# A change to a kernel

A Trainium2 kernel in raw Bass. Each change is traced through the code before it is run; then its result is given, and at the end why.

## The inputs

The reference program's inputs, by name, type and shape:

~~~text
x: float32 [8, 256, 320]
ctx_2048: float32 [8, 256, 512]
fside_S_0: float32 [256]
L0_xattn_Wq: float32 [320, 320]
L0_xattn_Wk: float32 [320, 512]
L0_xattn_Wv: float32 [320, 512]
L0_xattn_Wk_ip: float32 [320, 512]
L0_xattn_Wv_ip: float32 [320, 512]
L0_xattn_Wo: float32 [320, 320]
L0_xattn_bo: float32 [320]
L1_xattn_W_q: float32 [320, 320]
L1_xattn_W_k: float32 [512, 320]
L1_xattn_W_v: float32 [512, 320]
L1_xattn_W_k_ip: float32 [512, 320]
L1_xattn_W_v_ip: float32 [512, 320]
L1_xattn_W_out: float32 [320, 320]
L1_xattn_b_out: float32 [320]
~~~

## The kernel

This version passes the check below. Parts that the changes do not touch are left out, as marked.

~~~python
from contextlib import ExitStack
import numpy as np
import concourse.bass as bass
from concourse import mybir
F32 = mybir.dt.float32
F32R = mybir.dt.float32r
ALU = mybir.AluOpType
ACT = mybir.ActivationFunctionType
AX = mybir.AxisListType.X
B, S, C, E, H, D = 8, 256, 320, 512, 20, 16
U = 2 * B
TXT0 = 77
TXT1 = 252
NIP = 4
KC = 3
# ... lines 16 to 23 stand in the diff
VW = H * VS + 10
CHUNK = (128, 128, 64)
PARTS = ((0, 1), (2,))
JOBS = (("Qa", "Qb", "Kt", "Ka", "Kb", "KT", "V0", "V1", "V2"),
        ("Qa", "Qb", "Ka", "Kb", "V1", "V2", "G0", "G1"))
LOWS = (("Qa", "Qb", "Ka", "Kb", "KT"), ("Qa", "Qb", "Ka", "Kb", "G0", "G1"))
SIZE = {"Qa": 16, "Qb": 8, "Kt": 12, "KT": 3, "Ka": 24, "Kb": 12, "V0": 12, "V1": 12, "V2": 12, "G0": 12, "G1": 12}
# ... lines 31 to 39 stand in the diff
    before = 9 * u if u <= B else 9 * B + 8 * (u - B)
    return before + JOBS[lay(u)].index(job) + 1
def low_no(u, job):
    before = 5 * u if u <= B else 5 * B + 6 * (u - B)
# ... lines 44 to 54 left out
def plan(u, j):
    L, q = lay(u) if u >= 0 else 0, u * NP + j
    pace = () if u + 2 >= U else FIRST if u < 0 else PACE[lay(u + 2)]
    pieces = []
    if pace:
        before = sum(pace[:j])
        for n in thirds(pace[j]):
# ... lines 62 to 64 left out
                ends += SIZE[job]
                if before < ends <= before + n:
                    done.append(job)
            before += n
# ... lines 69 to 90 stand in the diff
    if u >= 1 and u <= B:
        if j in (1, 2):
            out += [("ot", u - 1, j - 1)]
        if j in (4, 5):
            out += [("op", u - 1, j - 4)]
    if u > B and folded(u - 1):
# ... lines 97 to 100 left out
        out += [("mix", u - 1, n) for n in {2: (0,), 3: (1, 2), 4: (3, 4), 5: (5, 6)}.get(j, ())]
# ... lines 102 to 131 left out
class Once:
    def __init__(self, engine):
        self.engine, self.met = engine, {}
    def wait_ge(self, sem, value):
        if value > self.met.get(id(sem), 0):
            self.met[id(sem)] = value
            self.engine.wait_ge(sem, value)
def build(nc, xT, cT, cipT, fs, Wq0, Wk0, Wv0, Wki0, Wvi0, Wo0, bo0,
          Wq1, Wk1, Wv1, Wki1, Wvi1, Wo1, bo1, ident_d, ind_d, hm_d, outT):
    with ExitStack() as ctx:
        def sb(name, shape, dt=F32):
            return ctx.enter_context(nc.sbuf_tensor(name, shape, dt))
        def ps(name):
            return ctx.enter_context(nc.psum_tensor(name, [128, 512], F32))
        def sem(name):
            return ctx.enter_context(nc.semaphore(name))
# ... lines 148 to 156 left out
        wk = sb("wk", [128, 2, EC, C], F32R)
        wv = sb("wv", [128, 2, EC, C], F32R)
        bo = [sb(f"bo{l}", [128, KC]) for l in range(2)]
        ident = sb("ident", [128, 128])
        ones = sb("ones", [128, 128])
# ... lines 162 to 168 stand in the diff
        khi = sb("khi", [128, KC, S], F32R)
        klo = sb("klo", [128, KC, S], F32R)
        VX_all = sb("VX", [128, 3 * VW])
        VX = [VX_all[:, VW * i:VW * i + VW] for i in range(3)]
        TI = VX_all[:, 0:4 * C].rearrange("p (r c n) -> p r c n", r=2, c=2)
        VY = [sb(f"VY{i}", [128, 2, VW]) for i in range(3)]
        VXh = [v[:, 0:H * VS].rearrange("p (h r) -> p h r", r=VS) for v in VX]
        VYh = [v[:, :, 0:H * VS].rearrange("p c (h r) -> p c h r", r=VS) for v in VY]
        P = sb("P", [128, PR, 2, 2 * S])
        Y = sb("Y", [128, PR, 2, 2 * S])
        kt = sb("kt", [128, C])
        vip = kt[96:128, :]
        y21 = sb("y21", [128, 32])
        ln2 = sb("ln2", [128, 1])
        flat = lambda a: a[:, :, :, :].rearrange("p a b c -> p (a b c)")
        G = [flat(wk)[:, 0:896], flat(wk)[:, 896:1792], flat(wv)[:, 0:896]]
        PH = [[flat(wv)[:, 896 + 512 * i:896 + 512 * i + 512] for i in range(2)], [flat(w)[:, at:at + 512] for w, at in ((wv, 1920), (wk, 1792))]]
        Vs = [sb(f"Vs{i}", [128, 512]) for i in range(2)]
        O2 = sb("O2", [128, 2, 2, C])
        O = [O2[:, i] for i in range(2)]
        rs = sb("rs", [128, 4, 4])
        ta = sb("ta", [128, 2, 64])
        tb = sb("tb", [128, 2, 64])
        ahi = sb("ahi", [128, KC, S], F32R)
        alo = sb("alo", [128, 2, S], F32R)
        m_sb = sb("m_sb", [128, 2, 2 * H])
        mhi = sb("mhi", [2 * H, S], F32R)
        mlo = sb("mlo", [2 * H, S], F32R)
# ... lines 197 to 212 left out
        rn = sb("rn", [128, 2, H])
        t1 = sb("t1", [128, 2, H, NIP])
        ex = sb("ex", [128, 2, H, NIP])
        mx = sb("mx", [128, 2, H])
# ... lines 217 to 226 left out
        sq1, sk1 = stage(Y, 0, KC), stage(Y, KC * C, EC)
        sv1 = stage(Y, 0, KC), stage(Y, (KC + EC) * C, 1)
# ... lines 229 to 231 left out
        qd = [[nc.dram_tensor(f"q{p}d{u}", shape, F32, kind="Internal").ap()
               for p, shape in enumerate(((2, 3, 128, S), (1, 3, 64, S)))] for u in range(U)]
        kd = [[nc.dram_tensor(f"k{p}d{u}", shape, F32, kind="Internal").ap()
               for p, shape in enumerate(((2, 3, 128, S), (1, 3, 64, S)))] for u in range(U)]
        vipd = nc.dram_tensor("vipd", (B, NIP * C), F32, kind="Internal").ap()
        x1d = nc.dram_tensor("x1d", (C, B * S), F32, kind="Internal").ap()
        pe_mx, pe_sc, pe_gp, pe_pv, pe_bg = (sem(f"pe_{n}") for n in ("mx", "sc", "gp", "pv", "bg"))
        pe_nt, pe_sr, pe_ot, pe_wt, pe_op, pe_mb, pe_ip = (
            sem(f"pe_{n}") for n in ("nt", "sr", "ot", "wt", "op", "mb", "ip"))
        ac_x, ac_c, ac_exp, ac_ph, ac_bg, ac_vs, ac_sr, ac_ot, ac_wt, ac_ex, ac_mb, ac_w, ac_set, ac_ip = (
# ... lines 242 to 248 stand in the diff
        l_c = sem("l_c")
        l_w = {n: sem(f"l_w_{n}") for n in ("ident", "q0", "k0", "ki0", "v0", "vi0", "o0", "q1", "k1", "v1", "o1", "ip1", "const")}
        l_ind = {u: sem(f"l_ind{u}") for u in (0, 1, 8, 9)}
        l_q, l_k = sem("l_q"), sem("l_k")
        l_ld = [[sem(f"l_ld{i}{m}") for m in range(KC)] for i in range(2)]
        l_m = [sem(f"l_m{i}") for i in range(2)]
        l_out, l_vip, l_vb, l_hm = sem("l_out"), sem("l_vip"), sem("l_vb"), sem("l_hm")
# ... lines 256 to 262 stand in the diff
            return l_ld[u % 2][m], 64 * (u // 2 + 1)
        held = {}
        left = {}
        bank_of = {}
        def projected(u, job):
            return bank_of["bg", u, job]
        def tensor_program(_):
            pe = Once(nc.tensor)
            mm = nc.tensor.matmul
            at = {}
            clock = [0]
            def freed(what):
                kind, a = what[0], what[1]
                if kind == "mx":
                    pe.wait_ge(dv_mx, a + 1)
# ... lines 278 to 283 left out
                elif kind == "sc":
                    pe.wait_ge(ac_exp, 2 * a + what[2] + 1)
                elif kind == "gp":
                    pe.wait_ge(dv_y, 2 * (a - B * NP) + what[2] + 1)
# ... lines 288 to 305 left out
            def take(*what):
                bank = min((b for b in pool if id(b) not in held), key=lambda b: at.get(id(b), 0))
                if id(bank) in left:
                    freed(left[id(bank)])
                left[id(bank)] = what
                held[id(bank)] = True
                bank_of[what] = bank
                return bank
            def give(bank):
                clock[0] += 1
                at[id(bank)] = clock[0]
                del held[id(bank)]
            def chain(out, pairs, signal=None):
                for n, (l, r) in enumerate(pairs):
                    made = mm(out, l, r, start=(n == 0), stop=(n == len(pairs) - 1))
# ... lines 321 to 334 left out
            def prepare(u):
                L = lay(u)
# ... lines 337 to 360 left out
                if L == 0:
# ... lines 362 to 364 left out
                    for m in range(KC):
                        made = nc.tensor.transpose(bank[0:CHUNK[m], 78 * m:78 * m + TXT0],
                                                   kt[0:TXT0, 128 * m:128 * m + CHUNK[m]], ident[0:TXT0, 0:TXT0])
                        if m == KC - 1:
                            made.then_inc(pe_bg, 1)
                        yield
                    give(bank)
                for job, ch, w in (("V0", 0, wv), ("V1", 0, wvi), ("V2", 1, wvi))[L:]:
                    bank = take("bg", u, job)
                    if L:
                        pe.wait_ge(lo_w["v1"], 2)
                    else:
                        pe.wait_ge(lo_w["v0" if job == "V0" else "vi0"], 1)
                    ts = slice(128 * ch, 128 * ch + 128)
                    yield from chain(bank[:, 0:C], [(c, v) for v, c in pairs512(w, slice(0, C), ts)], pe_bg)
                    give(bank)
                for ch in range(2 * L):
                    bank = take("bg", u, f"G{ch}")
                    ts = slice(128 * ch, 128 * ch + 128)
                    pairs = []
                    for k in range(EC):
# ... lines 386 to 401 stand in the diff
                pe.wait_ge(dv_mx, (u + 1) * H)
                pe.wait_ge(l_w["ident"], 16)
                for sc in range(2):
                    made = nc.tensor.transpose(bank[0:R, sc * 128:sc * 128 + 128], m_sb[:, sc, 0:R], ident[:, :])
                made.then_inc(pe_sr, 1)
                give(bank)
            def scores(q):
                u, j = divmod(q, NP)
                i = u % 2
# ... lines 411 to 420 stand in the diff
                i, k = u % 3, q - B * NP
                ph = PH[q % HR]
                bank = take("gp", q, dst)
                pe.wait_ge(ac_ph, 2 * k + 2)
                pe.wait_ge(ac_bg, job_no(u, "G1"))
                pe.wait_ge(dv_bg, low_no(u, "G1"))
                jobs = ((0, 0), (512, 0), (256, 1), (640, 1)) if dst == 0 else ((128, 0), (384, 1), (768, 1))
                for n, (col, src) in enumerate(jobs):
                    made = mm(bank[:, :], G[i][:, col:col + 128], ph[src], start=(n == 0), stop=(n == len(jobs) - 1))
                made.then_inc(pe_gp, 1)
                give(bank)
            def weigh(u, g):
                L, i = lay(u), u % 3
                last = u * NP + 2 * g + 1
                pe.wait_ge(ac_exp, 2 * last + 2)
                pe.wait_ge(ac_bg, job_no(u, "V2"))
                pe.wait_ge(dv_set, 2)
                if L == 0:
# ... lines 439 to 442 left out
                hs = [(j, 4 * g + j, (last - 1 + j // 2) % PR, slice(j % 2 * S, j % 2 * S + S)) for j in range(4)]
                if L == 0:
                    for j, h, p, ss in hs:
                        mm(pPV[32 * j:32 * j + 32, 0:S], VX[i][0:TXT0, VS * h:VS * h + 32],
                           P[0:TXT0, p, 0, ss], start=True, stop=True, tile_position=(0, 32 * j))
                    for ch in range(2):
                        for j, h, p, ss in hs:
                            made = mm(pPV[32 * j:32 * j + 32, S:2 * S], VY[i][:, ch, VS * h:VS * h + 32], P[:, p, ch, ss],
                                      start=(ch == 0), stop=(ch == 1), tile_position=(0, 32 * j))
                else:
# ... lines 453 to 456 left out
                    pe.wait_ge(dv_y, 2 * (last - B * NP) + 2)
                    for ch in range(2):
                        for j, h, p, ss in hs:
                            made = mm(pPV[32 * j:32 * j + 32, 0:S], y21[:, :], Y[:, p, ch, ss],
                                      start=False, stop=(ch == 1), tile_position=(0, 32 * j))
                made.then_inc(pe_pv, 1)
            def values_back(u, g):
# ... lines 464 to 466 left out
                for t in range(nt):
                    made = nc.tensor.transpose(bank[:, 128 * t:128 * t + 128], Vs[k][:, 128 * t:128 * t + 128], ident[:, :])
                made.then_inc(pe_nt, 1)
                give(bank)
            def attention_back(u, part):
# ... lines 472 to 476 left out
                if part == 0:
                    for k in range(2):
                        for sc in range(2):
                            made = nc.tensor.transpose(bank[:, k * S + sc * 128:k * S + sc * 128 + 128],
                                                       O[i][:, sc, 128 * k:128 * k + 128], ident[:, :])
                else:
                    for sc in range(2):
                        made = nc.tensor.transpose(bank[0:64, sc * 128:sc * 128 + 128], O[i][:, sc, 256:320], ident[:, :])
                made.then_inc(pe_ot, 1)
                give(bank)
            def image_weights_back(u):
                bank = take("wt", u)
                pe.wait_ge(dv_wt, u - B + 1)
                for sc in range(2):
                    made = nc.tensor.transpose(bank[0:H * NIP, sc * 128:sc * 128 + 128],
# ... lines 492 to 494 left out
            def output(u, part):
                L = lay(u)
# ... lines 497 to 503 left out
                for n, m in enumerate(PARTS[part]):
                    M = CHUNK[m]
                    pairs = pairs320(wo, 128 * m, M, ahi, alo)
                    for k, (l, r) in enumerate(pairs):
                        made = mm(bank[0:M, n * S:n * S + S], l, r, start=(k == 0), stop=(k == len(pairs) - 1 and u != U - 2))
                    if u == U - 2:
                        made = mm(bank[0:M, n * S:n * S + S], Mb[:, m * 128:m * 128 + M], wT[:, :], start=False, stop=True)
# ... lines 511 to 525 left out
            def image_values(u):
# ... lines 527 to 529 left out
                pairs = []
# ... lines 531 to 536 left out
            def image_tokens():
                for i, w in enumerate((wki1, wvi1)):
# ... lines 539 to 541 left out
                    for m in range(KC):
                        M = CHUNK[m]
                        for k in range(EC):
                            made = mm(bank[0:M, 32 * m:32 * m + 32], w[:, k, m * 128:m * 128 + M], cip[:, k, :],
                                      start=(k == 0), stop=(k == EC - 1))
                    made.then_inc(pe_ip, 1)
                    give(bank)
                bank = take("ip", 2)
                pe.wait_ge(dv_set, 3)
                for k in range(EC):
                    made = mm(bank[:, 0:32], ones[:, :], csq[:, k, :], start=(k == 0), stop=(k == EC - 1))
                made.then_inc(pe_ip, 1)
                give(bank)
                bank = take("ip", 3)
                for k in range(EC):
                    made = mm(bank[0:B * NIP, 0:C], cip[:, k, :], wvi1[:, k, :], start=(k == 0), stop=(k == EC - 1))
                made.then_inc(pe_ip, 1)
                give(bank)
            def repeat(n):
                bank = take("idle", n)
                for _ in range(n):
                    mm(bank[:, :], wki[:, 0, 0, 0:128], wki[:, 0, 1:3, 0:256], start=True, stop=True)
                give(bank)
            for _ in prepare(0):
                pass
            repeat(30)
            for u in range(-1, U):
                ahead = prepare(u + 2) if u + 2 < U else iter(())
# ... lines 570 to 576 stand in the diff
                        elif what == "shift":
                            shift_rows(*a)
                        elif what == "quad":
                            quad(*a)
                        elif what == "weigh":
                            weigh(*a)
                        elif what == "scores":
                            scores(*a)
# ... lines 585 to 607 left out
        def two(bank, M, n):
            return bank[0:M, 0:n * S].rearrange("p (c s) -> p c s", s=S)
        def job_parts(job):
            chunks = PARTS[0 if job[1] == "a" else 1]
            return CHUNK[chunks[0]], slice(chunks[0], chunks[-1] + 1), len(chunks)
        def store(engine, dma, u, job, part, planes, dram, signal):
            for tile, z, lows in planes:
                engine.wait_ge(ac_bg, job_no(u, job))
                if lows:
                    engine.wait_ge(dv_bg, low_no(u, job))
# ... lines 618 to 621 left out
        def store_queries(engine, dma, u, part):
            store(engine, dma, u, "Qb" if part else "Qa", part, ((qhi, 0, 0), (qhi, 2, 0), (qlo, 1, 1)), qd[u], l_q)
        def store_keys(engine, dma, u, part):
            job = "KT" if lay(u) == 0 else "Kb" if part else "Ka"
# ... lines 626 to 661 stand in the diff
            def copy(out, src):
                return act(out, src, ACT.Copy)
            def split_x(u):
                ac.wait_ge(l_x, 32 * (u + 1))
# ... lines 666 to 676 left out
            def split_w(W, src, landed, ks=slice(None)):
                ac.wait_ge(*landed)
                copy(W[:, 0, ks], src).then_inc(ac_w, 1)
            def projection(u, job):
                L, b, i = lay(u), u % B, u % 3
                bank = projected(u, job)
                ac.wait_ge(pe_bg, job_no(u, job))
                if job[0] == "Q":
                    M, cs, n = job_parts(job)
                    ac.wait_ge(l_q, 96 * u)
                    copy(qhi[0:M, cs, :], two(bank, M, n)).then_inc(ac_bg, 1)
# ... lines 688 to 695 left out
                elif job[0] == "K":
                    M, cs, n = job_parts(job)
                    src = two(bank, M, n)
                    ac.wait_ge(l_k, 96 * u)
                    if L == 0:
                        copy(khi[0:M, cs, TXT0:S], src[:, :, TXT0:S]).then_inc(ac_bg, 1)
                    else:
                        ac.wait_ge(ac_ip, 1)
                        copy(khi[0:M, cs, TXT1:S], kip[0:M, cs, NIP * b:NIP * b + NIP])
                        copy(khi[0:M, cs, 0:TXT1], src[:, :, 0:TXT1]).then_inc(ac_bg, 1)
                elif job[0] == "V":
                    src = bank[:, 0:C].rearrange("p (h d) -> p h d", d=D)
                    ac.wait_ge(dv_set, 2)
                    ac.wait_ge(pe_pv, NG * (u - 2))
                    if job == "V0":
                        copy(VXh[i][0:TXT0, :, 0:D], src[0:TXT0]).then_inc(ac_bg, 1)
                    elif job == "V1" and L == 0:
                        copy(VYh[i][64:128, 0, :, 0:D], src[64:128]).then_inc(ac_bg, 1)
                    else:
                        copy(VYh[i][:, int(job[1]) - 1, :, 0:D], src).then_inc(ac_bg, 1)
                else:
                    ch = int(job[1])
                    ac.wait_ge(pe_gp, 2 * NP * (u - B - 2))
                    ac.wait_ge(pe_bg, job_no(B - 1, "V2"))
                    copy(G[i][:, 256 * ch:256 * ch + 256], bank[:, 0:S]).then_inc(ac_bg, 1)
            def shift_rows(u):
                R = 2 * H if lay(u) == 0 else H
                ac.wait_ge(pe_sr, u + 1)
                if u:
                    ac.wait_ge(*rows_landed(u - 1))
                copy(mhi[0:R, :], bank_of["sr", u][0:R, 0:S]).then_inc(ac_sr, 1)
                if u < B:
                    rows_out(ac, nc.scalar.dma_start, u, ROWS_HI)
            def rounded_weights(q):
                k = q - B * NP
                for ch in range(2):
                    ac.wait_ge(pe_sc, 2 * q + ch + 1)
                    ac.wait_ge(pe_gp, 2 * (k - HR) + 2)
                    ac.wait_ge(po_y, 2 * (k - HR) + 2)
                    ac.wait_ge(pe_bg, job_no(B - 1, "V2"))
                    act(PH[q % HR][ch], bank_of["sc", q, ch][:, :], ACT.Exp, scale=0.25).then_inc(ac_ph, 1)
            def weights(q):
                twice = {"bias": ln2[:, 0:1]} if q >= B * NP else {}
                for ch in range(2):
                    ac.wait_ge(pe_sc, 2 * q + ch + 1)
                    ac.wait_ge(pe_pv, (q - PR) // 2 + 1)
                    ac.wait_ge(lo_w["ki0"], 1)
                    ac.wait_ge(lo_w["v0"], 1)
                    ac.wait_ge(dv_set, 1)
                    act(P[:, q % PR, ch, :], bank_of["sc", q, ch][:, :], ACT.Exp, scale=0.25, **twice).then_inc(ac_exp, 1)
            def evacuate(u, g):
                n = u * NG + g
                w = 2 * S if u < B else S
                ac.wait_ge(pe_pv, n + 1)
                ac.wait_ge(pe_nt, n - 1)
                copy(Vs[n % 2][:, 0:w], pPV[:, 0:w]).then_inc(ac_vs, 1)
            def attention_back(u, part):
                bank = bank_of["ot", u, part]
                ac.wait_ge(pe_ot, 2 * u + part + 1)
                ac.wait_ge(pe_op, 2 * u)
                if part == 0:
                    copy(ahi[:, 0:2, :], two(bank, 128, 2)).then_inc(ac_ot, 1)
                else:
                    copy(ahi[0:64, 2, :], bank[0:64, 0:S]).then_inc(ac_ot, 1)
            def image_weights(u):
                ac.wait_ge(dv_f, 2 * (u - B) + 2)
                act(ex[:, :, :, :], t1[:, :, :, :], ACT.Exp, scale=0.25).then_inc(ac_ex, 1)
            def image_tokens():
# ... lines 764 to 771 left out
                copy(vip, bank_of["ip", 3][0:B * NIP, 0:C]).then_inc(ac_ip, 1)
            def image_weights_back(u):
                ac.wait_ge(pe_wt, closing_no(u))
                ac.wait_ge(pe_op, 2 * u)
                ac.wait_ge(po_mix, U - 2 - B)
# ... lines 777 to 846 left out
        def vector_program(_):
            dv = Once(nc.vector)
            tt = nc.vector.tensor_tensor
            SUB, MUL, ADD = ALU.subtract, ALU.mult, ALU.add
# ... lines 851 to 858 left out
            def split_x(u):
                ks = (2,) if 0 < u < B + 2 else range(KC)
                for k in ks:
                    K = CHUNK[k]
# ... lines 863 to 876 left out
            def projection(u, job):
                L, b, i = lay(u), u % B, u % 3
# ... lines 879 to 887 left out
                elif job in ("Ka", "Kb"):
                    M, cs, n = job_parts(job)
                    src = two(bank, M, n)
                    if L == 0:
                        low(klo[0:M, cs, TXT0:S], src[:, :, TXT0:S], khi[0:M, cs, TXT0:S]).then_inc(dv_bg, 1)
                    else:
                        low(klo[0:M, cs, TXT1:S], kip[0:M, cs, NIP * b:NIP * b + NIP], khi[0:M, cs, TXT1:S])
                        low(klo[0:M, cs, 0:TXT1], src[:, :, 0:TXT1], khi[0:M, cs, 0:TXT1]).then_inc(dv_bg, 1)
                elif job == "V1" and L == 0:
                    dv.wait_ge(ac_bg, job_no(u, job))
                    nc.vector.memset(VYh[i][64:TXT0, 0, :, 0:D], 0.0).then_inc(dv_fix, 1)
                elif job[0] == "G":
                    ch = int(job[1])
                    hi = G[i][:, 256 * ch:256 * ch + 256]
                    n = 128 if ch == 0 else 256
                    lo = G[i][:, 512 + 128 * ch:512 + 128 * ch + n]
                    if ch == 0:
# ... lines 905 to 910 left out
                    copied = nc.vector.tensor_copy(VYh[i][:, ch, :, 16:20], bank[:, None, TXT1:S].to_broadcast([128, H, NIP]))
                    if u < B + 3:
                        then(copied)
                        settled()
                        nc.vector.memset(VYh[i][:, ch, :, 20:21], 1.0).then_inc(dv_vg, 1)
# ... lines 916 to 930 stand in the diff
                R = 2 * H if lay(u) == 0 else H
                dv.wait_ge(ac_sr, u + 1)
                if u:
                    dv.wait_ge(*rows_landed(u - 1))
                low(mlo[0:R, :], bank_of["sr", u][0:R, 0:S], mhi[0:R, :]).then_inc(dv_sr, 1)
            def quad(q, dst):
                k, p = q - B * NP, q % PR
                dv.wait_ge(pe_gp, 2 * k + dst + 1)
                dv.wait_ge(po_y, 2 * k + dst + 1)
                tt(Y[:, p, dst, :], bank_of["gp", q, dst][:, :], Y[:, p, dst, :], MUL).then_inc(dv_y, 1)
            def normalize(u, g):
                L, i, n = lay(u), u % 2, u * NG + g
                nt, col = (4, 16) if L == 0 else (2, 20)
                bank = bank_of["nt", n]
# ... lines 945 to 947 left out
                dv.wait_ge(lo_w["vi0"], 1)
# ... lines 949 to 953 left out
                if L == 0:
                    rb = rs[:, :, :, None].to_broadcast([128, 4, 4, D])
                    tt(ta[:, :, :].rearrange("p c (j d) -> p c j d", j=4), v[:, 0:2, :, 0:D], rb[:, 0:2], MUL)
                    tt(tb[:, :, :].rearrange("p c (j d) -> p c j d", j=4), v[:, 2:4, :, 0:D], rb[:, 2:4], MUL).then_inc(dv_nb, 1)
# ... lines 958 to 970 left out
            def image_softmax(u):
                b, k = u % B, u - B
                bc = lambda a: a[:, :, :, None].to_broadcast([128, 2, H, NIP])
                pairs = lambda a: a[:, :, :, :].rearrange("p c h n -> p (c h) n")
# ... lines 975 to 1011 left out
            def output(u, part):
                L, b = lay(u), u % B
# ... lines 1014 to 1017 left out
                for n, m in enumerate(PARTS[part]):
                    M = CHUNK[m]
                    dst = xres[0:M, u % 2, m, :]
                    made = nc.vector.scalar_tensor_tensor(dst, bank[0:M, n * S:n * S + S], bo[L][0:M, m:m + 1], dst, ADD, ADD)
                made.then_inc(dv_op, 1)
            def last_output(u):
                dv.wait_ge(l_r[u % 2], 32 * (u // 2 + 1))
                for m in range(KC):
                    M = CHUNK[m]
# ... lines 1027 to 1038 left out
                nc.vector.tensor_scalar(nrm[:, :], bank_of["ip", 2][:, 0:32], 1e-24, None, ALU.max).then_inc(dv_ip, 1)
            def image_values(u):
# ... lines 1041 to 1050 left out
                for v, dst in ((vhi, bdh), (vlo, bdl)):
                    for k in range(KC):
                        K = CHUNK[k]
                        made = tt(dst[0:K, k], v[0:K, k, None, NIP * b:NIP * b + NIP].bitcast(F32).to_broadcast([K, H, NIP]),
                                  hmask[0:K, k, :, None].to_broadcast([K, H, NIP]), MUL)
                made.then_inc(dv_bd, 1)
# ... lines 1057 to 1060 left out
            nc.vector.memset(y21[:, 21:22], 1.0).then_inc(dv_set, 1)
# ... lines 1062 to 1068 left out
            dv.wait_ge(po_v, 6)
# ... lines 1070 to 1074 left out
            for i in range(3):
                made = nc.vector.memset(VYh[i][64:TXT0, 0, :, 16:17], 0.0)
            made.then_inc(dv_set, 1)
            for job in JOBS[0]:
                projection(0, job)
            split_x(1)
            for u in range(-1, U):
# ... lines 1082 to 1088 stand in the diff
                                split_w(wq, sq1, "q1", 7)
                        elif what == "shift":
                            shift_rows(*a)
                        elif what == "quad":
                            quad(*a)
# ... lines 1094 to 1121 left out
        def gpsimd_program(_):
            po = Once(nc.gpsimd)
            tt = nc.gpsimd.tensor_tensor
            SUB, ADD, MUL, POW = ALU.subtract, ALU.add, ALU.mult, ALU.pow
            def split_x(u):
                for k in range(2):
                    po.wait_ge(ac_x, 3 * u + k + 1)
                    tt(klo[:, k, :], xin[:, k, :], khi[:, k, :].bitcast(F32), SUB).then_inc(lo_x, 1)
            def split_c(u):
                for k in range(EC):
                    po.wait_ge(ac_c, 4 * u + k + 1)
                    tt(clo[:, k, :], c_sb[:, k, :], chi[:, k, :].bitcast(F32), SUB).then_inc(lo_c, 1)
            def split_w(W, src, name, number, ks=slice(None)):
                po.wait_ge(ac_w, number)
                if name[0] == "o":
                    tt(W[:, 1, 0:2], src[:, 0:2], W[:, 0, 0:2].bitcast(F32), SUB)
                    tt(W[0:64, 1, 2], src[0:64, 2], W[0:64, 0, 2].bitcast(F32), SUB).then_inc(lo_w[name], 1)
                else:
                    tt(W[:, 1, ks], src, W[:, 0, ks].bitcast(F32), SUB).then_inc(lo_w[name], 1)
            def weights(q):
                k, p = q - B * NP, q % PR
                for ch in range(2):
                    po.wait_ge(ac_exp, 2 * q + ch + 1)
                    po.wait_ge(ac_ph, 2 * k + ch + 1)
                    po.wait_ge(pe_pv, (q - PR) // 2 + 1)
                    po.wait_ge(lo_w["k1"], 1)
                    po.wait_ge(lo_w["v1"], 2)
                    tt(Y[:, p, ch, :], P[:, p, ch, :], PH[q % HR][ch].bitcast(F32), SUB).then_inc(po_y, 1)
            def image_step(u, n):
                heads = lambda a: a.rearrange("p c (h d) -> p c h d", d=D)
                k, token = u - B, (n + 1) // 2
                at = 0 if n == 0 else 1
                po.wait_ge(dv_wt, k + 1)
                po.wait_ge(l_vb, 16 * (k + 1))
                po.wait_ge(pe_pv, NG * B)
                po.wait_ge(dv_add, k)
                po.wait_ge(po_q, 6 * k + n)
                if n in (0, 1, 3, 5):
                    tt(heads(TI[:, at]), w4[:, :, :, token:token + 1].to_broadcast([128, 2, H, D]),
                       heads(VB[:, token, None, :].to_broadcast([128, 2, C])), MUL).then_inc(po_q, 1)
                else:
                    tt(TI[:, 0], TI[:, 0], TI[:, 1], ADD).then_inc(po_mix if n == 6 else po_q, 1)
            def norms(u, g):
                hs = slice(*norm_parts(u)[g])
                n = hs.stop - hs.start
                po.wait_ge(dv_n2, norms_no(u, g))
                po.wait_ge(dv_st, u - B)
# ... lines 1169 to 1185 stand in the diff
                for j in range(NP):
                    for what, *a in plan(u, j):
                        if what == "weights" and a[0] >= B * NP:
                            weights(*a)
                        elif what == "back" and a[0] >= B and a[1] in norm_parts(a[0]):
                            norms(*a)
                        elif what == "mix":
                            image_step(*a)
                        elif what == "ip":
                            po.wait_ge(dv_ip, 2)
                            tt(invip[:, :], nrm[:, :], mhalf[:, 0:B * NIP], POW).then_inc(po_ip, 1)
                        elif what == "x" and 0 < a[0] < B + 2:
                            split_x(*a)
                        elif what == "c" and low_c(a[0]):
# ... lines 1200 to 1210 stand in the diff
                    if u == B + 1 and j == 1:
                        split_w(wo, so1, "o1", 11)
            norms(U - 1, NG - 1)
        def sync_program(_):
            sp = Once(nc.sync)
            dma = nc.sync.dma_start
            def load320(dst, src, signal, lo, n, at):
                dma(dst[:, 0:2, at:at + n], src[0:256, lo:lo + n].rearrange("(c p) n -> p c n", p=128)).then_inc(signal, 16)
                dma(dst[0:64, 2, at:at + n], src[256:320, lo:lo + n]).then_inc(signal, 16)
            def load512(dst, src, signal):
                dma(dst, src.rearrange("(c p) n -> p c n", p=128)).then_inc(signal, 16)
            def load_twice(dst, src, signal):
                dma(dst[64:128, 2, :], src[256:320, :]).then_inc(signal, 16)
                load320(dst, src, signal, 0, C, 0)
            def load_ctx(u):
                if u:
                    sp.wait_ge(lo_c, 4 * u)
                if u == B + 4:
                    sp.wait_ge(lo_w["o1"], 1)
# ... lines 1230 to 1241 stand in the diff
                for m in range(KC):
                    sp.wait_ge(dv_op, 2 * u + m + 1)
                    dma(outT[128 * m:128 * m + CHUNK[m], (u % B) * S:(u % B) * S + S],
                        xres[0:CHUNK[m], u % 2, m, :]).then_inc(l_out, 16)
            def load_x(u):
                if u:
                    sp.wait_ge(lo_x, 3 * u)
                if u >= B:
                    sp.wait_ge(l_x1[u - B], 48)
                load320(xin, x1d if u >= B else xT, l_x, (u % B) * S, S, 0)
            def load_image_values(u):
                sp.wait_ge(l_vip, 16)
                sp.wait_ge(po_mix, u - B)
                dma(VB_all[:, :], vipd[u - B:u - B + 1, :].to_broadcast([128, NIP * C])).then_inc(l_vb, 16)
            def load_residual(u):
                if u >= 2:
                    if u - 2 < B:
                        sp.wait_ge(l_x1[u - 2], 48)
                    else:
                        sp.wait_ge(l_out, 48 * (u - 2 - B + 1))
                if u >= B:
                    sp.wait_ge(l_x1[u - B], 48)
                load320(xres[:, u % 2], x1d if u >= B else xT, l_r[u % 2], (u % B) * S, S, 0)
            def result(u, part):
                b = u % B
                to, signal = (x1d, l_x1[b]) if u < B else (outT, l_out)
                sp.wait_ge(dv_op, 2 * u + part + 1)
# ... lines 1269 to 1360 left out
            sp.wait_ge(l_out, 16 * 3 * B)
            sp.wait_ge(l_x, 32 * U)
            sp.wait_ge(l_c, 16 * U)
# ... lines 1364 to 1369 left out
def kernel(**inputs):
    import numpy as _np
# ... lines 1372 to 1374 left out
    g = {k: _np.asarray(v) for k, v in inputs.items()}
    T = lambda a: _np.ascontiguousarray(a.T)
    def col(v):
        out = _np.zeros((3, 128), v.dtype)
        out[0], out[1], out[2, :64] = v[0:128], v[128:256], v[256:320]
        return T(out)
    ctx = g["ctx_2048"]
    ind = _np.zeros((4, 2, S), _np.float32)
# ... lines 1383 to 1393 stand in the diff
        "cT": T(ctx.reshape(B * S, E)),
        "cipT": T(ctx[:, TXT1:, :].reshape(B * NIP, E)),
        "fs": T(g["fside_S_0"].reshape(2, 128)),
        "Wq0": P(T(g["L0_xattn_Wq"])), "Wk0": P(T(g["L0_xattn_Wk"])), "Wv0": T(g["L0_xattn_Wv"]),
        "Wki0": P(T(g["L0_xattn_Wk_ip"])), "Wvi0": T(g["L0_xattn_Wv_ip"]), "Wo0": T(g["L0_xattn_Wo"]),
        "bo0": col(g["L0_xattn_bo"]),
        "Wq1": P(g["L1_xattn_W_q"]), "Wk1": P(g["L1_xattn_W_k"]), "Wv1": g["L1_xattn_W_v"],
        "Wki1": P(g["L1_xattn_W_k_ip"]), "Wvi1": g["L1_xattn_W_v_ip"], "Wo1": g["L1_xattn_W_out"],
        "bo1": col(g["L1_xattn_b_out"]),
        "ident": _np.eye(128, dtype=_np.float32), "ind": ind,
# ... lines 1404 to 1416 left out
~~~

## The check

Each version is built for the chip and then run in the instruction-level simulator with its race detector on. The run must end, and the outputs must be finite and agree with the reference within bounds. A version can fail by a data race, a semaphore race, a deadlock, NaN or inf, wrong values, a read of memory that it has not written, or a refusal by the build. The simulator fills memory that was never written with NaN and refuses most reads of bytes that still belong to an earlier tile.

## Change 1, to the kernel above

~~~diff
--- before.py
+++ after.py
@@ -16,8 +16,8 @@
 EC = 4
 NG = 5
 NP = H // 2
-KROWS = 96
-QROWS = 100
+KROWS = 48
+QROWS = 52
 PR = 3
 HR = 2
 VS = 22
@@ -31,9 +31,9 @@
 PACE = ((14, 14, 13, 12, 12, 11, 10, 10, 9, 6), (13, 13, 12, 12, 12, 11, 11, 10, 8, 6))
 FIRST = (9, 9, 9, 9, 9, 9, 9, 9, 9, 30)
 LATE_MAX = ((0, 0), (1, 0))
-MAXH = (3, 3, 3, 3, 3, 3, 2, 0, 0, 0)
-MAXF = (3, 3, 3, 3, 2, 2, 2, 2, 0, 0)
-SHIFT = 7
+MAXH = ((2, 2, 2, 1, 1, 1, 1, 0, 0, 0), (2, 1, 1, 1, 1, 1, 1, 2, 0, 0))
+MAXF = (2, 2, 1, 1, 1, 1, 1, 1, 0, 0)
+SHIFT = (7, 8)
 def lay(u):
     return u // B
 def job_no(u, job):
@@ -69,22 +69,22 @@
             pieces.append([("bg", n)] + [("done", u + 2, job) for job in done])
     else:
         pieces = [[], [], []]
-    many = MAXF if u < 0 else MAXH
-    heads = [("max", u + 1, h) for h in range(sum(many[:j]), sum(many[:j + 1]))] if u + 1 < U else []
-    first, rest = heads[:1], heads[1:]
+    many = MAXF if u < 0 else MAXH[L]
+    pairs = [("max", u + 1, p) for p in range(sum(many[:j]), sum(many[:j + 1]))] if u + 1 < U else []
+    rest = pairs[1:] if L == 0 else []
     out = []
-    if 0 <= u < U - 1 and j == SHIFT:
+    if 0 <= u < U - 1 and j == SHIFT[L]:
         out += [("shift", u + 1)]
     scores = [("scores", q + 1)] if u >= 0 and q + 1 < U * NP else []
     weigh = [("weigh", *divmod(q // 2 - 1, NG))] if q >= 2 and q % 2 == 0 else []
     weigh += [("weights", q + 1)] if scores else []
     if u >= B:
-        out += scores + weigh + [("quad", q, 0)] + first + [("quad", q, 1)]
+        out += scores + pairs + weigh + [("quad", q, 0), ("quad", q, 1)]
     elif (u, j) in LATE_MAX:
         out += scores + weigh
-        rest = heads
+        rest = pairs
     else:
-        out += scores + first + weigh
+        out += scores + pairs[:1] + weigh
     out += pieces[0] + pieces[1] + rest[:1] + pieces[2] + rest[1:]
     if q >= 2 and q % 2 == 0:
         out += [("back", *divmod(q // 2 - 1, NG))]
@@ -162,7 +162,7 @@
         mhalf = sb("mhalf", [128, 2 * H])
         fmask = sb("fmask", [128, 2])
         ind = sb("ind", [4, 2, S], F32R)
-        QP = [sb(f"QP{i}", [128, NP, 2, S], F32R) for i in range(2)]
+        QP = [sb(f"QP{i}", [128, NP, S], F32R) for i in range(2)]
         KP = [sb(f"KP{i}", [128, NP, S], F32R) for i in range(2)]
         qhi = sb("qhi", [128, KC, S], F32R)
         qlo = sb("qlo", [128, KC, S], F32R)
@@ -242,7 +242,7 @@
             sem(f"ac_{n}") for n in ("x", "c", "exp", "ph", "bg", "vs", "sr", "ot", "wt", "ex", "mb", "w", "set", "ip"))
         dv_q, dv_mx, dv_bg, dv_fix, dv_y, dv_nb, dv_o, dv_n2, dv_st, dv_sr, dv_ot, dv_op, dv_bd, dv_add, dv_f, dv_wt, dv_set, dv_ip, dv_vg = (
             sem(f"dv_{n}") for n in ("q", "mx", "bg", "fix", "y", "nb", "o", "n2", "st", "sr", "ot", "op", "bd", "add", "f", "wt", "set", "ip", "vg"))
-        po_y, po_rn, po_ip, po_set, po_v, po_big, po_q, po_mix = (sem(f"po_{n}") for n in ("y", "rn", "ip", "set", "v", "big", "q", "mix"))
+        po_y, po_rn, po_ip, po_set, po_v, po_q, po_mix = (sem(f"po_{n}") for n in ("y", "rn", "ip", "set", "v", "q", "mix"))
         lo_x, lo_c = sem("lo_x"), sem("lo_c")
         lo_w = {n: sem(f"lo_w_{n}") for n in ("q0", "k0", "ki0", "v0", "vi0", "o0", "q1", "k1", "v1", "o1")}
         l_x, l_x1, l_r = sem("l_x"), [sem(f"l_x1{b}") for b in range(B)], [sem(f"l_r{i}") for i in range(2)]
@@ -256,7 +256,7 @@
         ind_f = flat(P)[0:4, 2 * EC * C:2 * EC * C + S], flat(Y)[0:4, 2 * EC * C:2 * EC * C + S]
         def ind_ready(u):
             u = u if u < 2 else B + u % 2 if u >= B else u % 2
-            return l_ind[u], 16
+            return l_ind[u], 64 if u >= B else 32
         def rows_landed(u):
             return l_m[u % 2], 64 * (u // 2 + 1) if u < B else 256 + 32 * ((u - B) // 2 + 1)
         def pack_landed(u, m):
@@ -386,16 +386,18 @@
                         pairs += [(chi[:, k, ts], chi[:, k, :]), (chi[:, k, ts], clo[:, k, :]), (clo[:, k, ts], chi[:, k, :])]
                     yield from chain(bank[:, 0:S], pairs, pe_bg)
                     give(bank)
-            def maximum(u, h):
-                i, j, a = u % 2, h // 2, h % 2
-                bank = take("mx", u * H + h)
-                pe.wait_ge(*pack_landed(u, h // 8))
-                pe.wait_ge(po_set, 2 + u % 2)
+            def maxima(u, j):
+                i = u % 2
+                banks = [take("mx", u * H + 2 * j + a) for a in range(2)]
+                pe.wait_ge(*pack_landed(u, j // 4))
                 for sc in range(2):
-                    made = mm(bank[:, sc * S:sc * S + S], QP[i][0:KROWS, j, a, sc * 128:sc * 128 + 128],
-                              KP[i][0:KROWS, j, :], start=True, stop=True)
-                made.then_inc(pe_mx, 1)
-                give(bank)
+                    for a in range(2):
+                        rows = slice(64 * a, 64 * a + KROWS)
+                        made = mm(banks[a][:, sc * S:sc * S + S], QP[i][rows, j, sc * 128:sc * 128 + 128],
+                                  KP[i][rows, j, :], start=True, stop=True, tile_position=(64 * a, 0))
+                        if sc == 1:
+                            made.then_inc(pe_mx, 1)
+                            give(banks[a])
             def shift_rows(u):
                 R = 2 * H if lay(u) == 0 else H
                 bank = take("sr", u)
@@ -411,10 +413,14 @@
                 pe.wait_ge(*rows_landed(u))
                 pe.wait_ge(*pack_landed(u, j // 4))
                 pe.wait_ge(*ind_ready(u))
-                for ch in range(2):
-                    bank = take("sc", q, ch)
-                    mm(bank[:, :], KP[i][0:QROWS, j, ch * 128:ch * 128 + 128],
-                       QP[i][0:QROWS, j, :, :].rearrange("p a s -> p (a s)"), start=True, stop=True).then_inc(pe_sc, 1)
+                banks = [take("sc", q, ch) for ch in range(2)]
+                for n, (a, ch) in enumerate(((0, 0), (1, 1), (1, 0), (0, 1))):
+                    rows = slice(64 * a, 64 * a + QROWS)
+                    made = mm(banks[ch][:, a * S:a * S + S], KP[i][rows, j, ch * 128:ch * 128 + 128],
+                              QP[i][rows, j, :], start=True, stop=True, tile_position=(64 * a, 0))
+                    if n >= 2:
+                        made.then_inc(pe_sc, 1)
+                for bank in banks:
                     give(bank)
             def quad(q, dst):
                 u = q // NP
@@ -570,7 +576,7 @@
                 for j in range(NP):
                     for what, *a in plan(u, j):
                         if what == "max":
-                            maximum(*a)
+                            maxima(*a)
                         elif what == "bg":
                             for _ in range(a[0]):
                                 next(ahead)
@@ -626,36 +632,32 @@
             store(engine, dma, u, job, part, ((khi, 0, 0), (khi, 1, 0), (klo, 2, 1)), kd[u], l_k)
         def head_rows(dram, m):
             chunk = dram[m // 2][m % 2]
-            return chunk.rearrange("z (d j a) s -> (z d) j a s", a=2, d=D)
+            return chunk.rearrange("z (d a j) s -> (z d) a j s", a=2, d=D)
         def load_queries(engine, dma, u, m):
             i, js = u % 2, slice(4 * m, min(4 * m + 4, NP))
             engine.wait_ge(l_q, 96 * (u + 1))
-            engine.wait_ge(po_set, 2 + i)
             if u >= 2:
                 engine.wait_ge(pe_sc, 2 * ((u - 2) * NP + js.stop))
             for a in range(2):
-                dma(QP[i][48 * a:48 * a + 48, js, a, :].bitcast(F32), head_rows(qd[u], m)[:, :, a, :]).then_inc(l_ld[i][m], 16)
+                dma(QP[i][64 * a:64 * a + KROWS, js, :].bitcast(F32), head_rows(qd[u], m)[:, a]).then_inc(l_ld[i][m], 16)
         def load_keys(engine, dma, u, m):
             i, js = u % 2, slice(4 * m, min(4 * m + 4, NP))
             engine.wait_ge(l_k, 96 * (u + 1))
             if u >= 2:
                 engine.wait_ge(pe_sc, 2 * ((u - 2) * NP + js.stop))
             for a in range(2):
-                dma(KP[i][48 * a:48 * a + 48, js, :].bitcast(F32), head_rows(kd[u], m)[:, :, a, :]).then_inc(l_ld[i][m], 16)
-        ROWS_HI, ROWS_LO = [(96, mhi, 0), (98, mhi, H)], [(97, mlo, 0), (99, mlo, H)]
-        ROWS_ONE = [(96, mhi, 0), (97, mlo, 0)]
+                dma(KP[i][64 * a:64 * a + KROWS, js, :].bitcast(F32), head_rows(kd[u], m)[:, a]).then_inc(l_ld[i][m], 16)
+        ROWS_HI, ROWS_LO = [(0, mhi, 0), (2, mhi, H)], [(1, mlo, 0), (3, mlo, H)]
+        ROWS_ONE = [(0, mhi, 0), (1, mlo, 0)]
         def rows_out(engine, dma, u, rows):
             i = u % 2
             if u >= 2:
                 engine.wait_ge(pe_sc, 2 * (u - 1) * NP)
-            engine.wait_ge(po_set, 2 + i)
-            if u in (B, B + 1):
-                engine.wait_ge(po_big, u - B + 1)
             for r, tile, h0 in rows:
                 engine.wait_ge(ac_sr, u + 1)
                 if tile is mlo:
                     engine.wait_ge(dv_sr, u + 1)
-                dma(QP[i][r:r + 1, :, :, :].bitcast(F32), tile[h0:h0 + H, :].bitcast(F32)).then_inc(l_m[i], 16)
+                dma(QP[i][KROWS + r:128:64, :, :].bitcast(F32), tile[h0:h0 + H, :].bitcast(F32)).then_inc(l_m[i], 16)
         def scalar_program(_):
             ac = Once(nc.scalar)
             act = nc.scalar.activation
@@ -916,15 +918,15 @@
                     else:
                         copied.then_inc(dv_vg, 1)
             def maximum(u, h):
-                n = u * H + h
+                n, col = u * H + h, h % 2 * NP + h // 2
                 v = bank_of["mx", n][:, :].rearrange("p (c t) -> p c t", c=2)
                 dv.wait_ge(pe_mx, n + 1)
                 dv.wait_ge(pe_sr, u)
                 if u < B:
-                    nc.vector.tensor_reduce(m_sb[:, :, h], v[:, :, 0:TXT0], AX, ALU.max)
-                    nc.vector.tensor_reduce(m_sb[:, :, H + h], v[:, :, TXT0:S], AX, ALU.max).then_inc(dv_mx, 1)
+                    nc.vector.tensor_reduce(m_sb[:, :, col], v[:, :, 0:TXT0], AX, ALU.max)
+                    nc.vector.tensor_reduce(m_sb[:, :, H + col], v[:, :, TXT0:S], AX, ALU.max).then_inc(dv_mx, 1)
                 else:
-                    nc.vector.tensor_reduce(m_sb[:, :, h], v[:, :, 0:TXT1], AX, ALU.max)
+                    nc.vector.tensor_reduce(m_sb[:, :, col], v[:, :, 0:TXT1], AX, ALU.max)
                     dv.wait_ge(dv_f, 2 * (u - 3 - B) + 1)
                     nc.vector.tensor_copy(ipS[u % 3][:, :, h, :], v[:, :, TXT1:S]).then_inc(dv_mx, 1)
             def shift_rows(u):
@@ -1082,7 +1084,8 @@
                 for j in range(NP):
                     for what, *a in plan(u, j):
                         if what == "max":
-                            maximum(*a)
+                            for h in range(2):
+                                maximum(a[0], 2 * a[1] + h)
                         elif what == "done":
                             projection(*a)
                             if a == [B - 1, "Qb"]:
@@ -1169,17 +1172,12 @@
                 tt(rn[:, :, hs], n2[:, :, hs], mhalf[:, 0:2 * n].rearrange("p (c h) -> p c h", c=2), POW).then_inc(po_rn, 1)
             nc.gpsimd.memset(mhalf[:, :], -0.5).then_inc(po_set, 1)
             po.wait_ge(po_set, 1)
-            nc.gpsimd.memset(QP[0][:, :, :, :].bitcast(F32), 0.0).then_inc(po_set, 1)
-            po.wait_ge(po_set, 2)
             for i in range(3):
                 nc.gpsimd.memset(VX[i][:, :], 0.0).then_inc(po_v, 1)
                 nc.gpsimd.memset(VY[i][:, :, :], 0.0).then_inc(po_v, 1)
             po.wait_ge(po_v, 6)
             split_w(wv, sv0, "v0", 4)
             split_w(wvi, svi0, "vi0", 5)
-            po.wait_ge(lo_w["vi0"], 1)
-            nc.gpsimd.memset(QP[1][:, :, :, :].bitcast(F32), 0.0).then_inc(po_set, 1)
-            po.wait_ge(po_set, 3)
             split_x(1)
             split_c(1)
             for u in range(-1, U):
@@ -1200,11 +1198,6 @@
                             split_c(*a)
                     if u == 0 and j == 3:
                         split_w(wo, so0, "o0", 6)
-                    if u in (B - 1, B) and j == 3:
-                        po.wait_ge(pe_sc, 2 * u * NP)
-                        po.wait_ge(*((lo_c, 4 * (B + 2)) if u < B else (po_y, 10)))
-                        nc.gpsimd.memset(QP[(u + 1) % 2][KROWS:QROWS, :, :, :].bitcast(F32), 1e20).then_inc(po_big, 1)
-                        po.wait_ge(po_big, u - B + 2)
                     if u == B - 3 and j == NP - 1:
                         split_w(wvi, sv1[0], "v1", 9, slice(0, KC))
                         split_w(wvi, sv1[1], "v1", 10, slice(KC, EC))
@@ -1230,12 +1223,16 @@
                 load512(c_sb[:, :, :], cT[:, (u % B) * S:(u % B) * S + S], l_c)
             def load_ind(u):
                 i, L = u % 2, lay(u)
-                sp.wait_ge(po_set, 2 + i)
                 if u >= 2:
                     sp.wait_ge(pe_sc, 2 * (u - 1) * NP)
                 sp.wait_ge(ac_set, 2)
-                dma(KP[i][KROWS:QROWS, :, :].bitcast(F32),
-                    ind[:, L, None, :].to_broadcast([4, NP, S]).bitcast(F32)).then_inc(l_ind[u], 16)
+                for a in range(2):
+                    dma(KP[i][64 * a + KROWS:64 * a + QROWS, :, :].bitcast(F32),
+                        ind[:, L, None, :].to_broadcast([4, NP, S]).bitcast(F32)).then_inc(l_ind[u], 16)
+                    if L:
+                        sp.wait_ge(dv_set, 1)
+                        dma(QP[i][64 * a + KROWS + 2:64 * a + KROWS + 3, :, :].bitcast(F32),
+                            ones[0:2 * NP, :]).then_inc(l_ind[u], 16)
             def shift_rows(u):
                 rows_out(sp, dma, u, ROWS_LO if u < B else ROWS_ONE)
             def last_result(u):
@@ -1383,11 +1380,12 @@
     ind[0:2, 0, 0:TXT0] = -1.0
     ind[2:4, 0, TXT0:S] = -1.0
     ind[0:2, 1, 0:TXT1] = -1.0
-    ind[2, 1, TXT1:S] = -1.0
+    ind[2, 1, TXT1:S] = -1e20
     hm = _np.zeros((128, 3, H), _np.float32)
     for c in range(C):
         hm[c % 128, c // 128, c // D] = 1.0
-    order = _np.concatenate([_np.arange(128 * m, min(128 * m + 128, C)).reshape(-1, D).T.reshape(-1) for m in range(3)])
+    order = _np.concatenate([_np.arange(128 * m, min(128 * m + 128, C)).reshape(-1, 2, D).transpose(2, 1, 0).reshape(-1)
+                             for m in range(3)])
     P = lambda a: _np.ascontiguousarray(a[:, order])
     arrays = {
         "xT": T(g["x"].reshape(B * S, C)),
~~~

### Trace

1. Hunks in order.
- Constants: `KROWS` 48, `QROWS` 52.
- `MAXH`, `MAXF` count pairs; `SHIFT` is per layer.
- `plan`: `("max", u+1, p)` per pair, placed before `weigh` for u >= B.
- `QP` becomes [128, NP, S], half its size.
- `po_big` removed.
- `ind_ready`: 32 or 64.
- `maxima`: two banks, row tiles at 0 and 64.
- `scores`: two banks, four matmuls on row tiles 0 and 64, `pe_sc` on the last two.
- PE loop calls `maxima`.
- `head_rows`, `load_queries`, `load_keys`, `rows_out`: heads at partitions 0 and 64; `po_set`, `po_big` waits removed.
- DVE `maximum`: column `col` of `m_sb`.
- DVE loop: two `maximum` per pair.
- GpSimd: both zero memsets of `QP` and the 1e20 memset removed.
- `load_ind`: two `KP` DMAs, plus two `QP` DMAs from `ones` in layer 1.
- Host: `ind[2,1]` is -1e20, new `order`.

2. Plan counts. `MAXH[0]` = 2+2+2+1+1+1+1 = 10, `MAXH[1]` = 2+6+2 = 10, `MAXF` = 2+2+6 = 10, all equal to NP. In layer 0 `pairs[:1]` and `rest` cover every pair, the last at j=6, before shift at j=7. In layer 1 the last pairs stand at j=7, shift at j=8. For u=-1, L=0 and `SHIFT` is guarded by `0 <= u`. `shift_rows` waits `dv_mx >= (u+1)*H`, and DVE gives 2 increments for each of 10 pairs: 20 per u.

3. `pe_mx` order. At sc=1, a=0 increments first (head 2j, count u*H+2j+1), then a=1. DVE waits `pe_mx, n + 1` with n = u*H+h and reads `bank_of["mx", n]`. For u=0, j=0: count 1 releases bank 0, count 2 bank 1. For j=9: counts 19 and 20. The Trainium skill, "TensorE: Matmul & The Clock Gate", states that matmuls start and end in program order, so count 1 follows both writes of `banks[0]`. Row tile 0 writes only `banks[0]` and row tile 64 only `banks[1]`, so within `maxima` no bank sees two row tiles. `pack_landed(u, j // 4)` equals the old `h // 8`.

4. Layout. Host order for a chunk is (d, a, j) with head a+2j: `reshape(-1, 2, D)` gives [j, a, d], transposed to [d, a, j]. `head_rows` reads `(d a j)`. Chunk 0: j 0..3, source [48, 4, 256], destination `QP[64a:64a+48, 0:4, :]`. Chunk 2 has 64 rows, j size 2, `js` = 8:10. Shapes agree. The DMA count is still 4 per chunk, 64 per use of `l_ld`.

5. Shift rows. `col = h % 2 * NP + h // 2` puts even heads in 0..9 and odd heads in 10..19. `QP[i][48+r:128:64]` selects partitions 48+r and 112+r; r=3 gives 51 and 115. The destination holds 2*10*256 elements and the source `tile[h0:h0+20, :]` 20*256, ordered (a, j, s) on both sides. The stepped partition is dim 0 of a DMA pattern; the single-row step rule for dim 0 concerns compute engines. Whether the builder takes a step of 64 partitions is not shown. The DMA count per u is unchanged, so `rows_landed` holds.

6. Who writes the rows read, now that the memsets are gone? `maxima` reads rows 0..47 and 64..111, written by the loads under `pack_landed`. `scores` reads 0..51 and 64..115. In layer 0, `QP` rows 48, 50 (ROWS_HI) and 49, 51 (ROWS_LO) and their +64 twins come from `rows_out`, under `rows_landed(u)`. `KP` rows 48..51 and 112..115 come from `load_ind`, 2*16 = 32. In layer 1 rows 48, 49 are renewed, row 50 gets ones, and row 51 keeps the finite `mlo` values of u=6 or 7, multiplied by `ind[3,1]` = 0. The mask is 1 * -1e20, as the old 1e20 * -1. `l_ind` reaches 4*16 = 64, the full count. No unwritten row is read.

7. The `ones` DMA. The source `ones[0:20, :]` is 20*128 = 2560 elements and the destination 10*256 = 2560. It overwrites row 50 of `QP[i]`, last read by the scores of u-2: `sp.wait_ge(pe_sc, 2 * (u - 1) * NP)` = 140 for u=8 covers q up to 69, that is u=6. The earlier DMA write of that row landed before those scores. It waits `dv_set, 1`; the memset of `ones` is left out, so what count 1 covers is not visible.

8. Removed waits. `po_set` 2 and 3 are no longer produced, and four printed waiters (`maximum`, `load_queries`, `rows_out`, `load_ind`) lose their waits, as does GpSimd after its two memsets of `QP`. `po_big` loses producer and waiter together. `po.wait_ge(lo_w["vi0"], 1)` goes: the neighbours are `split_w(wvi...)` writing `wvi[:, 1]` and `split_x(1)` writing `klo` from `xin`, `khi`, which share no bytes as printed. `po.wait_ge(pe_sc...)` guarded only the memset.

9. `scores` by hand for q=0, with banks X (ch 0) and Y (ch 1):
- n=0: tile row 0, X[:, 0:256].
- n=1: tile row 64, Y[:, 256:512].
- n=2: tile row 64, X[:, 256:512], `pe_sc` = 1.
- n=3: tile row 0, Y[:, 0:256], `pe_sc` = 2.
ACT waits `2q+ch+1`: count 1 follows both halves of X, count 2 both halves of Y. The second `start=True` on a bank clears bits and not data, so the first half survives. The column layout (a s) matches `ss = j % 2 * S`.

10. Are the writes to one bank kept apart? X is written by n=0 from row tile 0 and n=2 from row tile 64; Y by n=1 from row tile 64 and n=3 from row tile 0. All four write 128 partitions, so every quadrant is shared. No wait stands between the four: n=0 and n=1 carry no increment, and the loop has no `pe.wait_ge`. The Trainium skill, "PSUM — Partial Sum Buffer", states that different row tiles cannot access one bank at the same time, that software must synchronize them, and that such a pair, in one tiling mode and one bank quadrant, raises the collision error at 4 or more fp32 columns per matmul. The ordering tries to space them by the array: n=0 and n=1 run together, n=2 must wait for tile 64, which n=1 holds, and n=0 ends before n=1. That clears X by implication of pipeline occupancy only. For Y, n=3 starts after n=2 starts, and n=2 starts streaming once n=1 has finished filling; the drain of one matmul overlaps the fill of the next, so n=1's last writes to Y can be in flight near n=3's start. Program order gives order of start and of end, not end before start. Nothing in the code makes n=0 complete before n=2, or n=1 before n=3.

11. Bank reuse across calls. `take` waits through `freed` for the reader of the previous contents (`ac_exp`, `dv_mx`), which follows the completion of the earlier matmuls, so a change of row tile between calls is ordered. Each call now holds two banks. `freed` waits on readers that stand earlier in the plan; the pool lines are left out, so no cycle can be shown. In layer 1 DVE meets the pair's reductions before `quad`, in the same plan order as PE.

12. Weighing. Counts, shapes, layout and written rows close in steps 2 to 8. The stepped-partition DMA rests on a builder rule that is not shown and the cover of `ones` on unseen lines; they give no finding. The fault that the printed lines do show is step 10: two row tiles write the same bank and quadrants with no semaphore between them, first at `scores(0)`, and on every call. The interleaved order argues for a pass if in-order occupancy of a tile counts as separation, but no line enforces it. The forecast is a PSUM bank conflict reported as a race.

Verdict before the run: it fails with a data race (chance of passing: 42 in 100).

### Result

The version failed with a data race.

~~~text
PsumBankConflict: PSUM bank conflict (core 0): PE WRITE(pB6) and the earlier PE WRITE(pB6) both use PSUM bank 7, partitions 0-31, and nothing orders them: the earlier instruction is PE instruction #295 and engine PE is only synchronized with PE instructions through #264. PSUM collision: two Tensor Engine matmuls from different row tiles (stationary operands at SBUF partitions 0 and 64, tiling mode 64x128) write the same PSUM bank quadrant (partitions 0-127 and 0-127) without ordering. The PE array runs different row tiles of one tiling mode concurrently; on trn2 this is NRT error 1004 (PSUM_COLLISION) at 4 or more fp32 columns per matmul and silently wrong sums at 1-2 columns.
Prior Instruction I-401 :  PE Matmult wait:S[dv_bg]>=9 out=[dt.float32@pB6_set:[[512, 128], [1, 256]]] in=[dt.float32r@QP0_set:[[2560, 52], [1, 256]], dt.float32r@KP0_set:[[2560, 52], [1, 128]]] start_tensor_calc=True stop_tensor_calc=True tile_size=(64, 128) tile_position=(0, 0) 
Current Instruction I-403 :  PE Matmult out=[dt.float32@pB6_set+256:[[512, 128], [1, 256]]] in=[dt.float32r@QP0_set+163840:[[2560, 52], [1, 256]], dt.float32r@KP0_set+163840:[[2560, 52], [1, 128]]] start_tensor_calc=True stop_tensor_calc=True tile_size=(64, 128) tile_position=(64, 0)  update:S[pe_sc]++1
~~~

## Why change 1 failed

Another version passed the same check. Against the failing version (the hunks that bear on the fault; 3 others are left out):

~~~diff
--- before.py
+++ after.py
@@ -413,15 +413,15 @@
                 pe.wait_ge(*rows_landed(u))
                 pe.wait_ge(*pack_landed(u, j // 4))
                 pe.wait_ge(*ind_ready(u))
-                banks = [take("sc", q, ch) for ch in range(2)]
-                for n, (a, ch) in enumerate(((0, 0), (1, 1), (1, 0), (0, 1))):
-                    rows = slice(64 * a, 64 * a + QROWS)
-                    made = mm(banks[ch][:, a * S:a * S + S], KP[i][rows, j, ch * 128:ch * 128 + 128],
-                              QP[i][rows, j, :], start=True, stop=True, tile_position=(64 * a, 0))
-                    if n >= 2:
-                        made.then_inc(pe_sc, 1)
-                for bank in banks:
-                    give(bank)
+                banks = [take("sc", q, a) for a in range(2)]
+                for ch in range(2):
+                    for a in range(2):
+                        rows = slice(64 * a, 64 * a + QROWS)
+                        made = mm(banks[a][:, ch * S:ch * S + S], KP[i][rows, j, ch * 128:ch * 128 + 128],
+                                  QP[i][rows, j, :], start=True, stop=True, tile_position=(64 * a, 0))
+                        if ch == 1:
+                            made.then_inc(pe_sc, 1)
+                            give(banks[a])
             def quad(q, dst):
                 u = q // NP
                 i, k = u % 3, q - B * NP
@@ -730,21 +730,22 @@
                     rows_out(ac, nc.scalar.dma_start, u, ROWS_HI)
             def rounded_weights(q):
                 k = q - B * NP
-                for ch in range(2):
-                    ac.wait_ge(pe_sc, 2 * q + ch + 1)
+                for a in range(2):
+                    ac.wait_ge(pe_sc, 2 * q + a + 1)
                     ac.wait_ge(pe_gp, 2 * (k - HR) + 2)
                     ac.wait_ge(po_y, 2 * (k - HR) + 2)
                     ac.wait_ge(pe_bg, job_no(B - 1, "V2"))
-                    act(PH[q % HR][ch], bank_of["sc", q, ch][:, :], ACT.Exp, scale=0.25).then_inc(ac_ph, 1)
+                    act(PH[q % HR][:, :, S * a:S * a + S], two(bank_of["sc", q, a], 128, 2), ACT.Exp, scale=0.25).then_inc(ac_ph, 1)
             def weights(q):
                 twice = {"bias": ln2[:, 0:1]} if q >= B * NP else {}
-                for ch in range(2):
-                    ac.wait_ge(pe_sc, 2 * q + ch + 1)
+                for a in range(2):
+                    ac.wait_ge(pe_sc, 2 * q + a + 1)
                     ac.wait_ge(pe_pv, (q - PR) // 2 + 1)
                     ac.wait_ge(lo_w["ki0"], 1)
                     ac.wait_ge(lo_w["v0"], 1)
                     ac.wait_ge(dv_set, 1)
-                    act(P[:, q % PR, ch, :], bank_of["sc", q, ch][:, :], ACT.Exp, scale=0.25, **twice).then_inc(ac_exp, 1)
+                    act(P[:, q % PR, :, S * a:S * a + S], two(bank_of["sc", q, a], 128, 2), ACT.Exp, scale=0.25,
+                        **twice).then_inc(ac_exp, 1)
             def evacuate(u, g):
                 n = u * NG + g
                 w = 2 * S if u < B else S
~~~

The new `scores` takes one bank per `ch` and writes each from both row tiles: `banks[ch][:, a * S:a * S + S]` with `tile_position=(64 * a, 0)`, in the order `((0, 0), (1, 1), (1, 0), (0, 1))`. I-401 is (a=0, ch=0): `pB6` columns 0..255, tile (0, 0). I-403 is (a=1, ch=0): `pB6_set+256`, tile (64, 0), operands at offset 163840 = 64 × 2560, carrying `pe_sc`++1. Both write partitions 0-127, and the loop has no `pe.wait_ge` between them.

The rule stands in the message and in the Trainium skill, "PSUM — Partial Sum Buffer": different row tiles must not write one bank quadrant together, and software has to synchronize them. The two agree. The passing kernel filled each bank with one matmul over `0:QROWS`, so no such pair existed.

The repair takes `take("sc", q, a)` and writes `banks[a][:, ch * S:ch * S + S]`, so each bank sees one row tile. That removes the pair: a cure. The ScalarE readers follow the new layout through `two(bank_of["sc", q, a], 128, 2)`.

On a chip such writes, where they overlap, raise error 1004 at these 256 columns; whether this interleaved order overlaps there is not run.

The trace in hindsight. Step 10 decided it: n=0 and n=2 share bank X from row tiles 0 and 64 with no wait, which is the pair I-401, I-403. Step 10's "clears X by implication of pipeline occupancy only" was a guess, and the message names X; its suspicion of Y (n=1, n=3) has the same cause, is not reported, and is gone in the passing version.

The printed hunks of the passing version leave `rows_out`, `load_ind` and `maxima` alone, so, provided the 3 left-out hunks leave them alone too, its pass settles, for the build and simulator only, the stepped-partition DMA (step 5), the `dv_set, 1` cover of `ones` (step 7) and the two-bank `take` (step 11). Steps 7 and 11 rested on left-out lines.

To carry over. When a change splits a matmul into row tiles with `tile_position`, list the bank and partitions each tile writes. Two row tiles of one tiling mode on one bank quadrant need a wait or an explicit drain between them, or separate banks; disjoint columns and an interleaved issue order do not separate them.
